# A change to a kernel

A Trainium2 kernel in raw Bass. Each change is traced through the code before it is run; then its result is given, and at the end why.

## The inputs

The reference program's inputs, by name, type and shape:

~~~text
x: float32 [8, 256, 256]
ctx_1024: float32 [8, 256, 256]
mask_BxS2_ff1: float32 [8, 256]
g_xattn: float32 [2]
g_ffn: float32 [2]
L0_ffn_Wg: float32 [256, 16]
L0_ffn_bg: float32 [16]
L0_ffn_W1: float32 [16, 256, 1024]
L0_ffn_b1: float32 [16, 1024]
L0_ffn_W2: float32 [16, 1024, 256]
L0_ffn_b2: float32 [16, 256]
L1_xattn_wq: float32 [256, 256]
L1_xattn_wk: float32 [256, 256]
L1_xattn_wv: float32 [256, 256]
L1_xattn_ln_gamma: float32 [256]
L1_xattn_ln_beta: float32 [256]
L1_xattn_dense_w: float32 [256, 256]
L1_xattn_dense_b: float32 [256]
L1_ffn_rn_g: float32 [256]
L1_ffn_rn_b: float32 [256]
L1_ffn_router_w: float32 [8, 256]
L1_ffn_router_b: float32 [8]
L1_ffn_ln_g: float32 [8, 256]
L1_ffn_ln_b: float32 [8, 256]
L1_ffn_w1: float32 [8, 256, 1024]
L1_ffn_b1: float32 [8, 1024]
L1_ffn_w2: float32 [8, 1024, 256]
L1_ffn_b2: float32 [8, 256]
~~~

## The kernel

This version passes the check below. Parts that the changes do not touch are left out, as marked.

~~~python
from contextlib import ExitStack
import numpy as np
import concourse.bass as bass
from concourse import mybir
F32, BF16, I32 = mybir.dt.float32, mybir.dt.bfloat16, mybir.dt.int32
ACT = mybir.ActivationFunctionType
ALU = mybir.AluOpType
AX = mybir.AxisListType
P = 128
B, S, D = 8, 256, 256
NT = B * S // P
H, DH = 16, 16
HU = 8
# ... lines 14 to 20 left out
    def __init__(self, c, reg=None):
        self.c, self.reg = c, reg
# ... lines 23 to 42 left out
def wait(e, sem, value):
    if not isinstance(value, int):
        e.wait_ge(sem, value)
        if e.engine in TICKS:
            e.sem_inc(TICKS[e.engine], 1)
    elif value > 0:
        e.wait_ge(sem, value)
LOOP_FROM, LOOPS = 3, 3
GROUPS = ((0, 2), (2, 4), (4, 8), (8, 12), (12, 16))
# ... lines 52 to 54 left out
def over_units(e, step, first=-2, last=NU + 2):
# ... lines 56 to 62 left out
def attention(nc, top, a, K):
    x_sb, ctx_sb, gates, identf = K["x"], K["ctx"], K["gates"], K["identf"]
    next_dve, next_pool, _, _ = K["ln_b"]
    x, ctx_in, g_x, g_f = a["x"], a["ctx_1024"], a["g_xattn"], a["g_ffn"]
    with ExitStack() as ctx:
        sb = lambda n, s, d: ctx.enter_context(nc.sbuf_tensor("a_" + n, s, d))
        ps = lambda n, s, d: ctx.enter_context(nc.psum_tensor(n, s, d))
        sem = top
# ... lines 71 to 97 left out
        s_g, s_tg = sem("s_g"), sem("s_tg")
        s_cst, s_ones = sem("s_cst"), sem("s_ones")
        s_st, s_rs, s_dv = sem("s_st"), sem("s_rs"), sem("s_dv")
# ... lines 101 to 108 left out
        block = ctx.enter_context(nc.Block())
        lin = K["lin"]
# ... lines 111 to 115 left out
        def _(e):
            def load(dst, src, i, s):
                t0, t1 = GROUPS[i]
                e.dma_start(dst[:, t0:t1, :], src.rearrange("b (c p) d -> p (b c) d", p=P)[:, t0:t1, :]).then_inc(s[i], 16)
# ... lines 120 to 160 left out
            over_units(e, step, -2, NU)
# ... lines 162 to 167 stand in the diff
            def cst(ins):
# ... lines 169 to 172 left out
            e.memset(x_sb[:, NT:, :], 0.0).then_inc(s_cst, 1)
# ... lines 174 to 264 left out
            def evac(m, g):
                k = m.times(2, g + 1)
                wait(e, s_pv, k)
                wait(e, s_ot, m.times(2, g))
                e.activation(ot[:], O[:, 0:S], ACT.Copy).then_inc(s_oe, 1)
# ... lines 270 to 487 left out
class Chain:
    def __init__(self, e, sem, count=0):
        self.e, self.sem, self.count = e, sem, count
    def __call__(self, ins):
        ins.then_inc(self.sem, 1)
        self.count += 1
        self.e.wait_ge(self.sem, self.count)
FF = 1024
NJ = FF // P
E0, CAP = 16, P
E1 = 8
TOK = B * S
PAIRS = 2 * TOK // P
SLOTS = PAIRS + E1 - 1
SKIP = 1 << 16
def clear_rows(e, table, K):
    for i in range(table.shape[0] // 1024):
        e.dma_start(table[i * 1024:(i + 1) * 1024, :].rearrange("(p c) d -> p c d", p=P),
                    K["zeros"][:].unsqueeze(1).to_broadcast([P, 8, D])).then_inc(K["s_zero"], 16)
        K["n_zero"] += 16
GT = 4
def layer_norm_rows(sem, name, x_sb, tmp, twice=False, eps=1e-5, before=None):
    stats, mv, vare, mhalf, rstd, nmr = tmp
    s_st, s_var, s_rs, s_nm, s_out = (sem(name + n) for n in ("_stats", "_var", "_rstd", "_nmr", "_out"))
    groups, powers = NT // GT, 2 if twice else 1
    order = [(g, 0) for g in range(groups)] if not twice else (
        [(0, 0)] + [v for g in range(1, groups) for v in ((g, 0), (g - 1, 1))] + [(groups - 1, 1)])
    cols = lambda g: slice(GT * g, GT * g + GT)
    done = [0]
    def dve(e, first=0, last=groups + powers - 1):
# ... lines 518 to 553 left out
    def pool(e, first=0, last=len(order) - 1):
# ... lines 555 to 570 left out
def first_max(c, e, lg, ne, mx, w, wm, oh, iw):
    sh = [P, NT, ne]
    c(e.tensor_reduce(mx, lg, axis=AX.X, op=ALU.max))
    c(e.tensor_tensor(w, lg, mx.unsqueeze(2).to_broadcast(sh), ALU.is_equal))
    c(e.tensor_tensor(w, w, iw, ALU.mult))
    c(e.tensor_reduce(wm, w, axis=AX.X, op=ALU.max))
    c(e.tensor_tensor(oh, w, wm.unsqueeze(2).to_broadcast(sh), ALU.is_equal))
def prefix_counts(e, counts, oh, ne, tri, ones):
    i = e.matmul(counts.rearrange("p t e -> p (t e)"), tri[:], oh[:].rearrange("p t e -> p (t e)"),
                 start=True, stop=True)
    for t in range(NT - 1):
        n = NT - 1 - t
# ... lines 583 to 589 stand in the diff
    AHEAD = GR - 2
    with ExitStack() as ctx:
        sb = lambda n, s, d: ctx.enter_context(nc.sbuf_tensor(pre + n, s, d))
        ps = lambda n, s, d: ctx.enter_context(nc.psum_tensor(pre + n, s, d))
        rows = sb("rows", [P, GR, D], F32)
        rT = sb("rT", [P, 2, 2, P], F32)
        hT = sb("hT", [P, 2, NJ, P], F32)
        col = sb("col", [P, 4, cols], F32)
        b2b = sb("b2b", [P, 4, D], F32)
        yo = sb("yo", [P, YR, D], F32)
        HP = [ps(f"HP{i}", [P, NJ, P], F32) for i in range(2)]
        Y = [ps(f"Y{i}", [P, 512], F32) for i in range(2)]
        T = [ps(f"T{i}", [P, 512], F32) for i in range(2)]
        turned, product = [t[:, 0:D] for t in T], [HP[1][:, 4 * i:4 * i + 4, :].rearrange("p a b -> p (a b)") for i in range(2)]
        s_rw = [sem(f"{pre}rw{i}") for i in range(GR)]
        s_in = [sem(f"{pre}in{i}") for i in range(4)]
        s_b2 = [sem(f"{pre}b2{i}") for i in range(4)]
        s_st = [sem(f"{pre}st{i}") for i in range(YR)]
        s_t, s_te, s_hp, s_h, s_d, s_y = (sem(pre + n) for n in ("t", "te", "hp", "h", "d", "y"))
        def landed(n, ring):
            return 16 * (n // ring + 1)
        with nc.Block() as block:
            @block.sync
            def _(e):
                def small(n):
                    r = n % 4
                    wait(e, s_h, 2 * (n - 4) + 2)
                    wait(e, s_te, n - 3)
                    wait(e, s_y, n - 3)
                    load_small(e, Unit(n), col[:, r], s_in[r], b2b[:, r], s_b2[r])
                def weights(n, second):
                    if ready <= n < tiles:
                        if second:
                            load(e, Unit(n), 1, w2[:, n % WR], s_w2[n % WR], lambda: wait(e, s_d, n - WR + 1))
                        else:
                            load(e, Unit(n), 0, w1[:, n % WR], s_w1[n % WR], lambda: wait(e, s_hp, 2 * (n - WR) + 2))
                small(0)
                small(1)
                for n in range(tiles):
                    weights(n + (WR - 1), False)
# ... lines 630 to 639 stand in the diff
                    wait(e, s_rw[n % GR], landed(n, GR))
                    wait(e, s_te, n - 1)
                    for k in range(2):
                        i = e.transpose(T[n % 2][:, P * k:P * k + P], rows[:, n % GR, P * k:P * k + P], K["identf"][:])
                    i.then_inc(s_t, 1)
                def up(n):
                    r = n % 2
                    wait(e, s_te, n + 1)
                    wait(e, s_w1[n % WR], landed(n, WR))
                    for j in range(NJ):
                        if j % 4 == 0:
                            wait(e, s_h, 2 * (n - 2) + j // 4 + 1)
                        for k in range(2):
                            i = e.matmul(HP[r][:, j, :], w1[:, n % WR, k, P * j:P * j + P], rT[:, r, k, :],
                                         start=(k == 0), stop=(k == 1))
                        if j % 4 == 3:
                            i.then_inc(s_hp, 1)
                def down(n):
                    r = n % 2
                    wait(e, s_w2[n % WR], landed(n, WR))
                    wait(e, s_y, n - 1)
                    for j in range(NJ):
                        if j % 4 == 0:
                            wait(e, s_h, 2 * n + j // 4 + 1)
                        i = e.matmul(Y[r][:, 0:D], hT[:, r, j, :], w2[:, n % WR, j, :], start=(j == 0), stop=(j == NJ - 1))
                    i.then_inc(s_d, 1)
# ... lines 666 to 680 left out
            def _(e):
                if side is not None:
                    side.scalar_head(e, turned, product)
                for n in range(tiles):
                    r = n % 2
                    wait(e, s_in[n % 4], landed(n, 4))
                    wait(e, s_d, n - 1)
                    for j in range(NJ):
                        if j % 4 == 0:
                            wait(e, s_hp, 2 * n + j // 4 + 1)
                        i = e.activation(hT[:, r, j, :], HP[r][:, j, :], func, bias=col[:, n % 4, j:j + 1])
                        if j % 4 == 3:
# ... lines 693 to 714 stand in the diff
                    if n >= YR:
                        e.wait_ge(s_st[n % YR], landed(n - YR, YR))
                    e.tensor_tensor(yo[:, n % YR], Y[n % 2][:, 0:D], b2b[:, n % 4], ALU.add).then_inc(s_y, 1)
                evac(0)
                for n in range(tiles + 1):
                    if n + 1 < tiles:
                        evac(n + 1)
                    if side is not None:
# ... lines 723 to 730 stand in the diff
                    r = n % GR
                    wait(e, s_t, n - GR + 1)
                    e.indirect_dma_start(rows[:, r], None, rows_dram, bass.IndirectOffsetOnAxis(ap=table[:, n, 0:1], axis=0),
                                         bounds_check=TOK - 1, oob_is_err=False).then_inc(s_rw[r], 16)
                def store(n):
                    wait(e, s_y, n + 1)
                    e.indirect_dma_start(y_dram, bass.IndirectOffsetOnAxis(ap=table[:, n, 1:2], axis=0), yo[:, n % YR],
                                         None, bounds_check=y_dram.shape[0] - 1, oob_is_err=False).then_inc(s_st[n % YR], 16)
                for n in range(AHEAD):
                    fetch(n)
                for n in range(tiles + 1):
                    if n + AHEAD < tiles:
                        fetch(n + AHEAD)
                    if n >= 1:
                        store(n - 1)
                    if side is not None:
# ... lines 747 to 787 stand in the diff
    in_tile(rhs[:, :, 0, :])
    c(oh_pos, pos.unsqueeze(2).to_broadcast([P, NT, P]), place.unsqueeze(1).to_broadcast([P, NT, P]), ALU.is_equal)
def list_scaled(e, rhs, part, token_tile, s):
# ... lines 791 to 797 stand in the diff
        i = e.matmul(lists, oh_pos[:, t, :], rhs[:, t].rearrange("p a n -> p (a n)"), start=(first and t == 0),
                     stop=(last and t == NT - 1))
    return i
def list_table(c, e, table, lists, n, f, ii):
    used, part, tile = (lists[:, n * i:n * i + n] for i in range(3))
# ... lines 803 to 808 left out
def switch_layer(nc, sem, a, K):
    x_sb, gates = K["x"], K["gates"]
    with ExitStack() as ctx:
        sb = lambda n, s, d: ctx.enter_context(nc.sbuf_tensor("b_" + n, s, d))
        gk = K["gk0"]
        table = sb("table", [P, E0, 2], I32)
        b1T = sb("b1T", [P, E0 * NJ], F32)
        s_par, s_b1, s_rt, s_sc, s_sd = (sem("b_" + n) for n in ("par", "b1", "rt", "sc", "scaled"))
        lin = K["lin"]
        lin.place(ctx, nc)
        with ExitStack() as c2:
            sb2 = lambda n, s, d: c2.enter_context(nc.sbuf_tensor("b_" + n, s, d))
            ps2 = lambda n, s, d: c2.enter_context(nc.psum_tensor("b_" + n, s, d))
# ... lines 822 to 828 left out
            part, ttile = sb2("part", [P, NT], F32), sb2("ttile", [P, NT], F32)
# ... lines 830 to 834 left out
            TB = 2
# ... lines 836 to 838 left out
            L = ps2("L", [P, 512], F32)
            C = ps2("C", [P, 512], F32)
# ... lines 841 to 847 left out
            with nc.Block() as block:
                @block.sync
                def _(e):
# ... lines 851 to 859 left out
                    e.wait_ge(s_sc, 16 * (NT // GT))
                    e.wait_ge(K["s_zero"], K["n_zero"])
                @block.gpsimd
                def _(e):
                    e.iota(iw[:], pattern=[[0, NT], [-1, E0]], base=E0, channel_multiplier=0,
                           allow_small_or_imprecise_dtypes=True).then_inc(s_io, 1)
# ... lines 866 to 872 stand in the diff
                        e.wait_ge(s_te, u + 1)
# ... lines 874 to 943 left out
        def load(e, n, second, dst, s, free):
            free()
            load_w0(e, a, n, second, dst, s)
# ... lines 947 to 954 stand in the diff
    else:
        src = a["L0_ffn_W1"].rearrange("e (k p) f -> p (e k) f", p=P)[:, bass.ds(n.times(2), 2), :]
# ... lines 957 to 960 left out
class KeysValues:
    def __init__(self, a, sb, sem, K, rows):
        self.a, self.K, self.key = a, K, rows
# ... lines 964 to 1003 left out
        sb = lambda n, s: ctx.enter_context(nc.sbuf_tensor("kv_" + n, s, F32))
# ... lines 1005 to 1030 left out
    def project(self, e, first, end, turned, product, arrived=None):
# ... lines 1032 to 1133 left out
    x_sb, gates, lin = K["x"], K["gates"], K["lin"]
    wq, wd, db, gam, bet = lin.wq, lin.wd, lin.db, lin.gam, lin.bet
    with ExitStack() as ctx:
        sb = lambda n, s, d=F32: ctx.enter_context(nc.sbuf_tensor("c_" + n, s, d))
        ps = lambda n: ctx.enter_context(nc.psum_tensor("c_" + n, [P, 512], F32))
        y0 = sb("y0", [P, NT, D])
# ... lines 1140 to 1415 left out
def top2_layer(nc, sem, a, K, out):
    x_sb, gates = K["x"], K["gates"]
    N_COL = NJ + 4
# ... lines 1419 to 1429 stand in the diff
        def load(e, n, second, dst, s, free):
            x, new = entry(e, n, 0, E1 - 1), entry(e, n, 1, 1)
            if second:
                src = a["L1_ffn_w2"].rearrange("e (j p) d -> p (e j) d", p=P)[:, bass.ds(x * NJ, NJ), :]
            else:
                src = a["L1_ffn_w1"].rearrange("e (k p) f -> p (e k) f", p=P)[:, bass.ds(x * 2, 2), :]
            free()
            e.dma_start(dst, src, **({} if n.reg is None and n.c < 2 else {"cond": new})).then_inc(s, 16)
        def load_small(e, n, col, s_col, b2, s_b2):
            x = entry(e, n, 0, E1 - 1)
            e.dma_start(col, par[:, bass.ds(x, 1), :]).then_inc(s_col, 16)
            e.dma_start(b2, a["L1_ffn_b2"][bass.ds(x, 1), :].to_broadcast([P, D])).then_inc(s_b2, 16)
        with ExitStack() as c2:
            sb2 = lambda n, s, d=F32: c2.enter_context(nc.sbuf_tensor("d_" + n, s, d))
            ps2 = lambda n, s, d=F32: c2.enter_context(nc.psum_tensor("d_" + n, s, d))
            raw = sb2("raw", [R_END, P])
            colT = sb2("colT", [P, R_END])
# ... lines 1447 to 1456 stand in the diff
            sf = sb2("sf", [P, 2 * HALF, E1])
# ... lines 1458 to 1466 stand in the diff
            li = sb2("li", [P, SLOTS], I32)
            T = [ps2(f"T{i}", [P, 2, 2, P]) for i in range(4)]
            L, C, G = ps2("L", [P, 512]), ps2("C", [P, 512]), ps2("G", [P, 512])
            Lv = L[:, 0:NT * E1].rearrange("p (t e) -> p t e", e=E1)
# ... lines 1471 to 1478 stand in the diff
                    half = lambda n: a["L1_ffn_" + n].rearrange("e (k i) -> (e k) i", i=P)
# ... lines 1480 to 1482 left out
                    e.dma_start(raw[R_W:R_RG, :], half("router_w")).then_inc(s_par, 16)
# ... lines 1484 to 1508 stand in the diff
                        e.wait_ge(s_te, u + 1)
# ... lines 1510 to 1514 left out
                    e.transpose(G[:, 0:R_END], raw[:], K["identf"][0:R_END, 0:R_END]).then_inc(s_cl, 1)
                    e.wait_ge(s_cl, 2)
                    for u in range(NT // 2):
# ... lines 1518 to 1522 left out
                        i.then_inc(s_t, 1)
# ... lines 1524 to 1527 left out
                    e.wait_ge(s_r2, AT_BOTH)
# ... lines 1529 to 1539 stand in the diff
                    e.activation(colT[:], G[:, 0:R_END], ACT.Copy).then_inc(s_cl, 1)
                    e.wait_ge(s_cl, 2)
# ... lines 1542 to 1552 stand in the diff
                    e.wait_ge(s_cl, 2)
                    for dst, r0, n in ((0, R_B1, NJ), (NJ, R_G, 2), (NJ + 2, R_B, 2)):
                        e.tensor_copy(par[:, :, dst:dst + n], colT[:, r0:r0 + n * E1].rearrange("p (e n) -> p e n", n=n)).then_inc(s_cl, 1)
                    for u in range(NT // 2):
                        e.wait_ge(s_t, u + 1)
                        wait(e, s_l, u - 3)
                        for k in range(2):
                            i = e.tensor_scalar(xT[:, u % 4, :, k, :], T[u % 4][:, :, k, :], colT[:, R_RG + k:R_RG + k + 1],
                                                colT[:, R_RB + k:R_RB + k + 1], ALU.mult, ALU.add)
                        i.then_inc(s_te, 1)
                    e.wait_ge(s_l, NT // 2)
# ... lines 1564 to 1583 stand in the diff
                    c(e.tensor_copy(tf, i8[:, 1, :]))
                    c(e.tensor_tensor_scan(endt, one8, tf, 0.0, ALU.mult, ALU.add))
# ... lines 1586 to 1590 left out
                    c(e.tensor_scalar(es[:, 0, :], es[:, 0, :], float(E1 - 1), None, ALU.min))
                    c(e.memset(es[:, 1, 0:2], 1.0))
# ... lines 1593 to 1620 stand in the diff
    K["w2"] = ctx.enter_context(nc.sbuf_tensor(pre + "down", [P, tiles, NJ, D], F32))
    K["s_w1"] = [sem(f"{pre}up{i}") for i in range(tiles)]
    K["s_w2"] = [sem(f"{pre}down{i}") for i in range(tiles)]
    K["w_ready"] = 0
    return ctx
class Phase:
    def __init__(self, nc):
        self.nc, self.held = nc, []
# ... lines 1629 to 1637 left out
def program(nc, a, out):
    with ExitStack() as ctx:
        sb = lambda n, s, d: ctx.enter_context(nc.sbuf_tensor(n, s, d))
        sem = lambda n: ctx.enter_context(nc.semaphore(n))
        K = {"x": sb("x_sb", [P, NT + 2, D], F32), "ctx": sb("ctx_sb", [P, NT + 2, D], F32),
             "gates": sb("gates", [P, 8], F32)}
        for q in (mybir.EngineType.Pool, mybir.EngineType.SP):
            TICKS[q] = ctx.enter_context(nc.semaphore(f"tick_{len(TICKS)}"))
        K["identf"] = sb("identf", [P, P], F32)
# ... lines 1647 to 1650 left out
                   sb("mhalf", [P, NT], F32), sb("rstd", [P, NT + 2], F32),
                   sb("nmr", [P, NT + 2], F32))
# ... lines 1653 to 1659 stand in the diff
        tmp = (sb("stats2", [P, NT, 6], F32), sb("mv2", [P, NT, 2], F32), sb("vare2", [P, NT], F32), K["ln"][3],
               sb("rstd2", [P, NT], F32), sb("nmr2", [P, NT], F32))
        rows = sb("rows_sb", [P, NT, D], F32)
        K["lin"] = KeysValues(a, sb, sem, K, rows)
        K["ln_b"] = layer_norm_rows(sem, "b_ln", K["x"], tmp)
        K["ln_d"] = layer_norm_rows(sem, "d_ln", K["x"], tmp, twice=True), rows
# ... lines 1666 to 1691 left out
~~~

## The check

Each version is built for the chip and then run in the instruction-level simulator with its race detector on. The run must end, and the outputs must be finite and agree with the reference within bounds. A version can fail by a data race, a semaphore race, a deadlock, NaN or inf, wrong values, a read of memory that it has not written, or a refusal by the build. The simulator fills memory that was never written with NaN and refuses most reads of bytes that still belong to an earlier tile. The race detector takes semaphore waits and drains, with what follows from them, as order. Queue order serves between TensorE's matmuls and transposes, except in the row-tile case below; on another engine it does not order a compute instruction's write after an earlier compute instruction's read, whatever the distance. It also counts as data races, when nothing orders them, two engines on one PSUM bank and 32-partition quadrant, reads included; two matmuls from different row tiles of one tiling mode into one bank and quadrant; and two Pool instructions in which different Q7 cores both read or both write the same 16 partitions, the cores being counted from each operand's start partition. A wait on an engine's compute instruction covers its earlier compute instructions. Most reads of SBUF or PSUM bytes last written under another tensor's name are refused, padding included.

## Change 1, to the kernel above

~~~diff
--- before.py
+++ after.py
@@ -162,6 +162,7 @@
             e.wait_ge(s_q6[NU % 4], 96 * (NU // 4 + 1))
             e.wait_ge(s_zr, 1)
             clear_rows(e, K["y0"], K)
+            clear_rows(e, K["firsts"], K)
         @block.gpsimd
         def _(e):
             c = [0]
@@ -583,7 +584,7 @@
         i = e.matmul(counts[:, t + 1:NT, :], ones[:], oh[:, t:t + 1, :].to_broadcast([P, n, ne]),
                      start=False, stop=True, skip_group_check=True)
     return i
-def expert_tiles(nc, sem, pre, K, tiles, rows_dram, y_dram, table, func, cols, affine, load, load_small, then=None, side=None):
+def expert_tiles(nc, sem, pre, K, tiles, rows_dram, y_dram, table, func, cols, load, load_small, side=None):
     w1, w2, s_w1, s_w2, ready = K["w1"], K["w2"], K["s_w1"], K["s_w2"], K["w_ready"]
     WR = len(s_w1)
     GR, YR = 8, 4
@@ -630,10 +631,6 @@
                     weights(n + (WR - 2), True)
                     if n + 2 < tiles:
                         small(n + 2)
-                if then is not None:
-                    for r in range(YR):
-                        e.wait_ge(s_st[r], 16 * ((tiles - 1 - r) // YR + 1))
-                    then.load(e)
             @block.tensor
             def _(e):
                 def turn_rows(n):
@@ -693,22 +690,13 @@
                             i.then_inc(s_h, 1)
                     if side is not None:
                         side.scalar(e, n)
-                if then is not None:
-                    then.store(e)
             @block.vector
             def _(e):
                 def evac(n):
                     r = n % 2
                     wait(e, s_t, n + 1)
                     wait(e, s_hp, 2 * (n - 2) + 2)
-                    if affine:
-                        wait(e, s_in[n % 4], landed(n, 4))
-                        for k in range(2):
-                            i = e.tensor_scalar(rT[:, r, k, :], T[r][:, P * k:P * k + P], col[:, n % 4, NJ + k:NJ + k + 1],
-                                                col[:, n % 4, NJ + 2 + k:NJ + 3 + k], ALU.mult, ALU.add)
-                    else:
-                        i = e.tensor_copy(rT[:, r].rearrange("p k t -> p (k t)"), T[r][:, 0:2 * P])
-                    i.then_inc(s_te, 1)
+                    e.tensor_copy(rT[:, r].rearrange("p k t -> p (k t)"), T[r][:, 0:2 * P]).then_inc(s_te, 1)
                 def out(n):
                     wait(e, s_d, n + 1)
                     wait(e, s_b2[n % 4], landed(n, 4))
@@ -723,8 +711,6 @@
                         side.vector(e, n, Y[1][:, 0:D])
                     if n >= 1:
                         out(n - 1)
-                if then is not None:
-                    then.add(e)
             @block.gpsimd
             def _(e):
                 def fetch(n):
@@ -747,41 +733,206 @@
                         side.pool(e, n)
                 for r in range(YR):
                     e.wait_ge(s_st[r], 16 * ((tiles - 1 - r) // YR + 1))
-class AddRows:
-    def __init__(self, ctx, nc, sem, y_dram, weights, x_sb, out):
-        self.y_dram, self.weights, self.x_sb, self.out = y_dram, weights, x_sb, out
-        self.yg = ctx.enter_context(nc.sbuf_tensor("yg", [P, len(weights), NT, D], F32))
-        self.s_g = [sem(f"yg{i}") for i in range(NT // 2)]
-        self.s_c, self.s_o = sem("yg_sum"), sem("yg_out")
-    def load(self, e):
-        n = len(self.weights)
-        for u in range(NT // 2):
-            for k in range(n):
-                e.dma_start(self.yg[:, k, 2 * u:2 * u + 2, :],
-                            self.y_dram.rearrange("(k t p) d -> p (k t) d", k=n, p=P)[:, NT * k + 2 * u:NT * k + 2 * u + 2, :]
-                            ).then_inc(self.s_g[u], 16)
-    def add(self, e):
-        n = len(self.weights)
-        for t in range(NT):
-            if t % 2 == 0:
-                e.wait_ge(self.s_g[t // 2], 16 * n)
-            for k in range(n):
-                if k:
-                    e.wait_ge(self.s_c, t * n + k)
-                e.scalar_tensor_tensor(self.x_sb[:, t, :], self.yg[:, k, t, :], self.weights[k][:, t:t + 1],
-                                       self.x_sb[:, t, :], ALU.mult, ALU.add).then_inc(self.s_c, 1)
-    def store(self, e):
-        for t in range(0, NT, 2):
-            e.wait_ge(self.s_c, (t + 2) * len(self.weights))
-            e.dma_start(self.out.rearrange("b (c p) d -> p (b c) d", p=P)[:, t:t + 2, :], self.x_sb[:, t:t + 2, :]
-                        ).then_inc(self.s_o, 16)
-        e.wait_ge(self.s_o, 16 * (NT // 2))
+def top2_tiles(nc, sem, K, table, cols, load, load_small, out, s_gt):
+    w1, w2, s_w1, s_w2, ready = K["w1"], K["w2"], K["s_w1"], K["s_w2"], K["w_ready"]
+    WR, tiles = len(s_w1), SLOTS
+    GR, YR, FR = 8, 4, 4
+    AHEAD = GR - 3
+    outs = out.rearrange("b s d -> (b s) d")
+    with ExitStack() as ctx:
+        sb = lambda n, s: ctx.enter_context(nc.sbuf_tensor("e1_" + n, s, F32))
+        ps = lambda n, s: ctx.enter_context(nc.psum_tensor("e1_" + n, s, F32))
+        rows = sb("rows", [P, GR, 2 * D])
+        rT = sb("rT", [P, 2, 2, P])
+        hT = sb("hT", [P, 2, NJ, P])
+        col = sb("col", [P, 4, cols])
+        b2b = sb("b2b", [P, 4, D])
+        gate = sb("gate", [P, 4, 1])
+        yo = sb("yo", [P, YR, D])
+        first = sb("first", [P, FR, D])
+        fo = sb("fo", [P, FR, D])
+        HP = [ps(f"HP{i}", [P, NJ, P]) for i in range(2)]
+        Y = [ps(f"Y{i}", [P, 512]) for i in range(2)]
+        T = [ps(f"T{i}", [P, 512]) for i in range(2)]
+        s_rw = [sem(f"e1_rw{i}") for i in range(GR)]
+        s_in = [sem(f"e1_in{i}") for i in range(4)]
+        s_b2 = [sem(f"e1_b2{i}") for i in range(4)]
+        s_g = [sem(f"e1_g{i}") for i in range(4)]
+        s_fs = [sem(f"e1_fs{i}") for i in range(YR)]
+        s_fg = [sem(f"e1_fg{i}") for i in range(FR)]
+        s_os = [sem(f"e1_os{i}") for i in range(FR)]
+        s_t, s_te, s_hp, s_h, s_d, s_b, s_y, s_sum, s_f, s_z = (
+            sem("e1_" + n) for n in ("t", "te", "hp", "h", "d", "b", "y", "sum", "f", "z"))
+        def landed(n, ring):
+            return 16 * (n // ring + 1)
+        with nc.Block() as block:
+            @block.sync
+            def _(e):
+                def small(n):
+                    r = n % 4
+                    wait(e, s_h, 2 * (n - 4) + 2)
+                    wait(e, s_te, n - 3)
+                    wait(e, s_b, n - 3)
+                    load_small(e, Unit(n), col[:, r], s_in[r], b2b[:, r], s_b2[r])
+                def weights(n, second):
+                    if ready <= n < tiles:
+                        if second:
+                            load(e, Unit(n), 1, w2[:, n % WR], s_w2[n % WR], lambda: wait(e, s_d, n - WR + 1))
+                        else:
+                            load(e, Unit(n), 0, w1[:, n % WR], s_w1[n % WR], lambda: wait(e, s_hp, 2 * (n - WR) + 2))
+                small(0)
+                small(1)
+                for n in range(tiles):
+                    weights(n + (WR - 1), False)
+                    weights(n + (WR - 2), True)
+                    if n + 2 < tiles:
+                        small(n + 2)
+            @block.tensor
+            def _(e):
+                def turn_rows(n):
+                    wait(e, s_rw[n % GR], landed(n, GR))
+                    wait(e, s_te, n - 1)
+                    for k in range(2):
+                        i = e.transpose(T[n % 2][:, P * k:P * k + P], rows[:, n % GR, P * k:P * k + P], K["identf"][:])
+                    i.then_inc(s_t, 1)
+                def up(n):
+                    r = n % 2
+                    wait(e, s_te, n + 1)
+                    wait(e, s_w1[n % WR], landed(n, WR))
+                    for j in range(NJ):
+                        if j % 4 == 0:
+                            wait(e, s_h, 2 * (n - 2) + j // 4 + 1)
+                        for k in range(2):
+                            i = e.matmul(HP[r][:, j, :], w1[:, n % WR, k, P * j:P * j + P], rT[:, r, k, :],
+                                         start=(k == 0), stop=(k == 1))
+                        if j % 4 == 3:
+                            i.then_inc(s_hp, 1)
+                def down(n):
+                    r = n % 2
+                    wait(e, s_w2[n % WR], landed(n, WR))
+                    wait(e, s_b, n - 1)
+                    for j in range(NJ):
+                        if j % 4 == 0:
+                            wait(e, s_h, 2 * n + j // 4 + 1)
+                        i = e.matmul(Y[r][:, 0:D], hT[:, r, j, :], w2[:, n % WR, j, :], start=(j == 0), stop=(j == NJ - 1))
+                    i.then_inc(s_d, 1)
+                turn_rows(0)
+                for n in range(tiles + 1):
+                    if n < tiles:
+                        up(n)
+                    if n + 1 < tiles:
+                        turn_rows(n + 1)
+                    if n >= 1:
+                        down(n - 1)
+            @block.scalar
+            def _(e):
+                for n in range(tiles):
+                    r = n % 2
+                    wait(e, s_in[n % 4], landed(n, 4))
+                    wait(e, s_d, n - 1)
+                    for j in range(NJ):
+                        if j % 4 == 0:
+                            wait(e, s_hp, 2 * n + j // 4 + 1)
+                        i = e.activation(hT[:, r, j, :], HP[r][:, j, :], ACT.Gelu, bias=col[:, n % 4, j:j + 1])
+                        if j % 4 == 3:
+                            i.then_inc(s_h, 1)
+            @block.vector
+            def _(e):
+                def evac(n):
+                    r = n % 2
+                    wait(e, s_t, n + 1)
+                    wait(e, s_hp, 2 * (n - 2) + 2)
+                    wait(e, s_in[n % 4], landed(n, 4))
+                    for k in range(2):
+                        i = e.tensor_scalar(rT[:, r, k, :], T[r][:, P * k:P * k + P], col[:, n % 4, NJ + k:NJ + k + 1],
+                                            col[:, n % 4, NJ + 2 + k:NJ + 3 + k], ALU.mult, ALU.add)
+                    i.then_inc(s_te, 1)
+                def result(n):
+                    r = n % YR
+                    wait(e, s_d, n + 1)
+                    wait(e, s_b2[n % 4], landed(n, 4))
+                    if n >= YR:
+                        e.wait_ge(s_fs[r], landed(n - YR, YR))
+                    e.tensor_tensor(yo[:, r], Y[n % 2][:, 0:D], b2b[:, n % 4], ALU.add).then_inc(s_b, 1)
+                    e.wait_ge(s_g[n % 4], landed(n, 4))
+                    e.wait_ge(s_b, n + 1)
+                    e.tensor_scalar(yo[:, r], yo[:, r], gate[:, n % 4, 0:1], None, ALU.mult).then_inc(s_y, 1)
+                def total(n):
+                    r = n % FR
+                    if n >= FR:
+                        e.wait_ge(s_os[r], landed(n - FR, FR))
+                    e.wait_ge(s_y, n + 1)
+                    e.tensor_tensor(fo[:, r], yo[:, n % YR], rows[:, n % GR, D:2 * D], ALU.add).then_inc(s_sum, 1)
+                    e.wait_ge(s_fg[r], landed(n, FR))
+                    e.wait_ge(s_sum, n + 1)
+                    e.tensor_tensor(fo[:, r], fo[:, r], first[:, r], ALU.add).then_inc(s_f, 1)
+                e.memset(first[:], 0.0).then_inc(s_z, 1)
+                e.memset(gate[:], 0.0).then_inc(s_z, 1)
+                evac(0)
+                for n in range(tiles + 2):
+                    if n + 1 < tiles:
+                        evac(n + 1)
+                    if 2 <= n <= tiles:
+                        total(n - 2)
+                    if 1 <= n <= tiles:
+                        result(n - 1)
+                    if n == tiles + 1:
+                        total(n - 2)
+            @block.gpsimd
+            def _(e):
+                by = lambda n, i: bass.IndirectOffsetOnAxis(ap=table[:, n, i:i + 1], axis=0)
+                def fetch(n):
+                    r = n % GR
+                    wait(e, s_t, n - GR + 1)
+                    wait(e, s_f, n - GR + 1)
+                    e.indirect_dma_start(rows[:, r], None, K["rows2"], by(n, 0), bounds_check=TOK - 1, oob_is_err=False
+                                         ).then_inc(s_rw[r], 16)
+                def fetch_gate(n):
+                    wait(e, s_y, n - 3)
+                    e.indirect_dma_start(gate[:, n % 4], None, K["gate2"], by(n, 1), bounds_check=2 * TOK - 1, oob_is_err=False
+                                         ).then_inc(s_g[n % 4], 16)
+                def fetch_first(n):
+                    r = n % FR
+                    for m in range(max(0, n - YR), n):
+                        e.wait_ge(s_fs[m % YR], landed(m, YR))
+                    wait(e, s_f, n - FR + 1)
+                    e.indirect_dma_start(first[:, r], None, K["firsts"], by(n, 2), bounds_check=TOK - 1, oob_is_err=False
+                                         ).then_inc(s_fg[r], 16)
+                def store_first(n):
+                    e.wait_ge(s_y, n + 1)
+                    e.indirect_dma_start(K["firsts"], by(n, 1), yo[:, n % YR], None, bounds_check=TOK - 1, oob_is_err=False
+                                         ).then_inc(s_fs[n % YR], 16)
+                def store_total(n):
+                    e.wait_ge(s_f, n + 1)
+                    e.indirect_dma_start(outs, by(n, 2), fo[:, n % FR], None, bounds_check=TOK - 1, oob_is_err=False
+                                         ).then_inc(s_os[n % FR], 16)
+                for n in range(AHEAD):
+                    fetch(n)
+                e.wait_ge(s_z, 2)
+                e.wait_ge(s_gt, 16)
+                fetch_gate(0)
+                fetch_gate(1)
+                for n in range(tiles + 2):
+                    if n + AHEAD < tiles:
+                        fetch(n + AHEAD)
+                    if 1 <= n <= tiles:
+                        if n + 1 < tiles:
+                            fetch_gate(n + 1)
+                        fetch_first(n - 1)
+                        store_first(n - 1)
+                    if n >= 2:
+                        store_total(n - 2)
+                for r in range(YR):
+                    e.wait_ge(s_fs[r], 16 * ((tiles - 1 - r) // YR + 1))
+                for r in range(FR):
+                    e.wait_ge(s_os[r], 16 * ((tiles - 1 - r) // FR + 1))
 def number_rows(e, place, part, ttile, k, s):
     for dst, pattern, base, mul in ((place, [[1, P]], 0, 0), (part, [[0, NT]], 0, 1), (ttile, [[1, NT]], k * NT, 0)):
         e.iota(dst[:], pattern=pattern, base=base, channel_multiplier=mul, allow_small_or_imprecise_dtypes=True).then_inc(s, 1)
 def store_rows(e, rows_dram, src, s_ln, s):
     for g in range(NT // GT):
-        e.wait_ge(s_ln, GT * g + GT)
+        if s_ln is not None:
+            e.wait_ge(s_ln, GT * g + GT)
         e.dma_start(rows_dram.rearrange("(t p) d -> p t d", p=P)[:, GT * g:GT * g + GT, :], src[:, GT * g:GT * g + GT, :]
                     ).then_inc(s, 16)
 def list_operands(c, oh_pos, rhs, pos, in_tile, place):
@@ -791,7 +942,7 @@
     if part is not None:
         e.activation(rhs[:, :, 1, :], rhs[:, :, 0, :], ACT.Copy, scale=part[:, 0:1]).then_inc(s, 1)
     else:
-        e.tensor_tensor(rhs[:, :, 2, :], rhs[:, :, 0, :], token_tile[:].unsqueeze(2).to_broadcast([P, NT, rhs.shape[3]]),
+        e.tensor_tensor(rhs[:, :, 2, :], rhs[:, :, 0, :], token_tile.unsqueeze(2).to_broadcast([P, NT, rhs.shape[3]]),
                         ALU.mult).then_inc(s, 1)
 def list_products(e, lists, oh_pos, rhs, first, last):
     for t in range(NT):
@@ -866,7 +1017,7 @@
                     number_rows(e, place, part, ttile, 0, s_io)
                     lin.unstage(e)
                     e.wait_ge(s_rt, 1)
-                    list_scaled(e, rhs, None, ttile, s_sd)
+                    list_scaled(e, rhs, None, ttile[:], s_sd)
                 @block.tensor
                 def _(e):
                     def logits(u):
@@ -947,8 +1098,7 @@
         def load_small(e, n, col, s_col, b2, s_b2):
             e.dma_start(col, b1T[:, bass.ds(n.times(NJ), NJ)]).then_inc(s_col, 16)
             e.dma_start(b2, a["L0_ffn_b2"][bass.ds(n.times(1), 1), :].to_broadcast([P, D])).then_inc(s_b2, 16)
-        expert_tiles(nc, sem, "e0_", K, E0, K["rows"], K["y0"], table, ACT.Relu, NJ, False, load, load_small,
-                     side=lin)
+        expert_tiles(nc, sem, "e0_", K, E0, K["rows"], K["y0"], table, ACT.Relu, NJ, load, load_small, side=lin)
 def load_w0(e, a, n, second, dst, s):
     if second:
         src = a["L0_ffn_W2"].rearrange("e (j p) d -> p (e j) d", p=P)[:, bass.ds(n.times(NJ), NJ), :]
@@ -1419,11 +1569,11 @@
     R_B1, R_G, R_B, R_W, R_RG, R_RB, R_END = 0, 64, 80, 96, 112, 114, 116
     with ExitStack() as ctx:
         sb = lambda n, s, d=F32: ctx.enter_context(nc.sbuf_tensor("d_" + n, s, d))
-        gk = [sb(f"gk{i}", [P, NT]) for i in range(2)]
-        table = sb("table", [P, SLOTS, 2], I32)
+        table = sb("table", [P, SLOTS, 3], I32)
         par = sb("par", [P, E1, N_COL])
         etab = sb("etab", [P, 2, SLOTS], I32)
         s_par, s_rt, s_sc, s_et = sem("d_par"), sem("d_rt"), sem("d_sc"), sem("d_et")
+        s_od, s_gc, s_gt = sem("d_od"), sem("d_gc"), sem("d_gt")
         s_sd = [sem("d_scaled_act"), sem("d_scaled_pool")]
         def entry(e, n, k, top):
             return e.value_load(etab[0:1, k, bass.ds(n.times(1), 1)], min_val=0, max_val=top)
@@ -1447,10 +1597,13 @@
             rb = sb2("rb", [P, E1])
             xT = sb2("xT", [P, 4, 2, 2, P])
             lg, w, iw, cb = (sb2(n, [P, NT, E1]) for n in ("lg", "w", "iw", "cb"))
-            oh = [sb2(f"oh{i}", [P, NT, E1]) for i in range(2)]
+            ohs, w2 = sb2("ohs", [P, 2, NT, E1]), sb2("w2", [P, 2, NT, E1])
+            oh = [ohs[:, i] for i in range(2)]
             both = sb2("both", [P, NT, E1], BF16)
             asum = sb2("asum", [P, E1], BF16)
-            t1 = sb2("t1", [P, 8, NT])
+            t1 = sb2("t1", [P, 12, NT])
+            later, order, high = (sb2(n, [P, 2, NT]) for n in ("later", "order", "high"))
+            gcat, gT = sb2("gcat", [P, 2, NT]), sb2("gT", [2 * NT, P])
             t8 = sb2("t8", [P, 6, E1])
             i8 = sb2("i8", [P, 2, E1], I32)
             HALF = (SLOTS + 1) // 2
@@ -1458,9 +1611,9 @@
             sg = sb2("sg", [P, SLOTS, E1])
             es = sb2("es", [P, 2, SLOTS])
             place = sb2("place", [P, P])
-            part, ttile = sb2("part", [P, NT]), [sb2(f"ttile{i}", [P, NT]) for i in range(2)]
-            si = sb2("si", [P, 2, NT], I32)
-            stl, spos = sb2("stl", [P, 2, NT]), sb2("spos", [P, 2, NT])
+            part, ttile = sb2("part", [P, NT]), [sb2("ttile0", [P, NT])]
+            si, sj = sb2("si", [P, 2, NT], I32), sb2("sj", [P, 2, NT], I32)
+            s1, stl, spos = (sb2(n, [P, 2, NT]) for n in ("s1", "stl", "spos"))
             ohp = [sb2(f"ohp{i}", [P, NT, P], BF16) for i in range(2)]
             rhs = [sb2(f"rhs{i}", [P, NT, 3, SLOTS], BF16) for i in range(2)]
             lf = sb2("lf", [P, 2, SLOTS])
@@ -1471,8 +1624,8 @@
             Cv = C[:, 0:NT * E1].rearrange("p (t e) -> p t e", e=E1)
             (ln_dve, ln_pool, ln_act, s_ln), z = K["ln_d"]
             s_t, s_te, s_l, s_cn, s_ex, s_r2, s_io, s_cl = (sem("d_" + n) for n in ("t", "te", "l", "cn", "ex", "r2", "io", "cl"))
-            N_PAR, N_IO = 16 * 7, 6
-            AT_BOTH, AT_DIFF = 15, 16
+            N_PAR, N_IO = 16 * 7, 5
+            AT_BOTH, AT_DIFF, AT_LATER, AT_GATES = 15, 16, 6, 8
             with nc.Block() as block:
                 @block.sync
                 def _(e):
@@ -1484,25 +1637,27 @@
                     e.dma_start(raw[R_RG:R_RB, :], a["L1_ffn_rn_g"].rearrange("(k i) -> k i", i=P)).then_inc(s_par, 16)
                     e.dma_start(raw[R_RB:R_END, :], a["L1_ffn_rn_b"].rearrange("(k i) -> k i", i=P)).then_inc(s_par, 16)
                     e.dma_start(rb[:], a["L1_ffn_router_b"].rearrange("(o n) -> o n", o=1).to_broadcast([P, E1])).then_inc(s_par, 16)
-                    store_rows(e, K["rows"], z, s_ln, s_sc)
+                    store_rows(e, K["rows2"][:, D:2 * D], x_sb, None, s_sc)
+                    store_rows(e, K["rows2"][:, 0:D], z, s_ln, s_sc)
                     e.wait_ge(s_et, 1)
                     for n in range(2):
                         load(e, Unit(n), 0, K["w1"][:, n], K["s_w1"][n], lambda: None)
                         load(e, Unit(n), 1, K["w2"][:, n], K["s_w2"][n], lambda: None)
-                    e.wait_ge(s_sc, 16 * (NT // GT))
+                    e.wait_ge(s_gc, 2)
+                    e.dma_start(K["gate2"].rearrange("(o p) d -> o (p d)", p=P), gT[:]).then_inc(s_gt, 16)
+                    e.wait_ge(s_sc, 32 * (NT // GT))
                 @block.gpsimd
                 def _(e):
                     e.iota(iw[:], pattern=[[0, NT], [-1, E1]], base=E1, channel_multiplier=0,
                            allow_small_or_imprecise_dtypes=True).then_inc(s_io, 1)
                     number_rows(e, place, part, ttile[0], 0, s_io)
-                    e.iota(ttile[1][:], pattern=[[1, NT]], base=NT, channel_multiplier=0,
-                           allow_small_or_imprecise_dtypes=True).then_inc(s_io, 1)
                     e.iota(sf[:], pattern=[[1, HALF], [HALF, 2], [0, E1]], base=0, channel_multiplier=0,
                            allow_small_or_imprecise_dtypes=True).then_inc(s_io, 1)
                     ln_pool(e)
+                    e.wait_ge(s_od, AT_LATER)
                     for k in range(2):
-                        e.wait_ge(s_rt, 2 * k + 1)
-                        list_scaled(e, rhs[k], None, ttile[k], s_sd[1])
+                        e.wait_ge(s_rt, k + 1)
+                        list_scaled(e, rhs[k], None, later[:, k, :], s_sd[1])
                 @block.tensor
                 def _(e):
                     def logits(u):
@@ -1529,11 +1684,13 @@
                     prefix_counts(e, Cv, both, E1, K["tri"], K["onesb"])
                     e.matmul(G[:, 256:256 + E1], K["onesb"][:], asum[:], start=True, stop=True).then_inc(s_cn, 1)
                     for k in range(2):
-                        e.wait_ge(s_rt, 2 * k + 2)
+                        e.wait_ge(s_rt, k + 3)
                         for q in range(2):
                             e.wait_ge(s_sd[q], k + 1)
                         i = list_products(e, L[:, 256:256 + 3 * SLOTS], ohp[k], rhs[k], k == 0, k == 1)
                     i.then_inc(s_cn, 1)
+                    e.wait_ge(s_od, AT_GATES)
+                    e.transpose(G[0:2 * NT, 0:P], gcat[:].rearrange("p o t -> p (o t)"), K["identf"][:]).then_inc(s_gc, 1)
                 @block.scalar
                 def _(e):
                     e.wait_ge(s_cl, 1)
@@ -1542,11 +1699,13 @@
                     for t in range(NT):
                         ln_act(e, t, z)
                     e.wait_ge(s_r2, AT_DIFF)
-                    e.activation(t1[:, 5, :], t1[:, 4, :], ACT.Exp).then_inc(s_ex, 1)
-                    e.wait_ge(s_io, 6)
+                    e.activation(t1[:, 4, :], t1[:, 3, :], ACT.Exp).then_inc(s_ex, 1)
+                    e.wait_ge(s_io, N_IO)
                     for k in range(2):
-                        e.wait_ge(s_rt, 2 * k + 1)
+                        e.wait_ge(s_rt, k + 1)
                         list_scaled(e, rhs[k], part, None, s_sd[0])
+                    e.wait_ge(s_gc, 1)
+                    e.activation(gT[:], G[0:2 * NT, 0:P], ACT.Copy).then_inc(s_gc, 1)
                 @block.vector
                 def _(e):
                     ln_dve(e)
@@ -1564,20 +1723,21 @@
                     e.wait_ge(s_io, N_IO)
                     e.wait_ge(s_par, N_PAR)
                     c = Chain(e, s_r2)
-                    m1, m2, wm, s1, dif, ed, pp = (t1[:, i, :] for i in range(7))
+                    m1, m2, wm, dif, ed, pp, ga, gb = (t1[:, i, :] for i in range(8))
                     tf, endt, base, one8 = (t8[:, i, :] for i in range(4))
                     sh = [P, NT, E1]
                     c(e.tensor_tensor(lg[:], Lv, rb[:].unsqueeze(1).to_broadcast([P, NT, E1]), ALU.add))
-                    first_max(c, e, lg[:], E1, m1, w[:], wm, oh[0][:], iw[:])
-                    c(e.scalar_tensor_tensor(lg[:], oh[0][:], -3.0e38, lg[:], ALU.mult, ALU.add))
-                    first_max(c, e, lg[:], E1, m2, w[:], wm, oh[1][:], iw[:])
-                    c(e.tensor_tensor(both[:], oh[0][:], oh[1][:], ALU.add))
+                    first_max(c, e, lg[:], E1, m1, w[:], wm, oh[0], iw[:])
+                    c(e.scalar_tensor_tensor(lg[:], oh[0], -3.0e38, lg[:], ALU.mult, ALU.add))
+                    first_max(c, e, lg[:], E1, m2, w[:], wm, oh[1], iw[:])
+                    c(e.tensor_tensor(both[:], oh[0], oh[1], ALU.add))
                     c(e.memset(one8, 1.0))
                     with nc.allow_low_precision("counts of at most 16"):
                         c(e.tensor_reduce(asum[:], both[:].rearrange("p t e -> p e t"), axis=AX.X, op=ALU.add))
                     assert c.count == AT_BOTH
                     c(e.tensor_tensor(dif, m2, m1, ALU.subtract))
                     assert c.count == AT_DIFF
+                    o = Chain(e, s_od)
                     e.wait_ge(s_cn, 1)
                     c(e.tensor_scalar(i8[:, 0, :], G[:, 256:256 + E1], float(P - 1), None, ALU.add))
                     c(e.tensor_scalar(i8[:, 1, :], i8[:, 0, :], 7, None, ALU.logical_shift_right))
@@ -1593,28 +1753,43 @@
                     c(e.tensor_tensor(es[:, 1, 2:SLOTS], es[:, 0, 2:SLOTS], es[:, 0, 0:SLOTS - 2], ALU.not_equal))
                     e.tensor_copy(etab[:], es[:]).then_inc(s_et, 1)
                     r = Chain(e, s_rt)
+                    sh2 = [P, NT, SLOTS]
+                    c(e.tensor_tensor(w2[:], ohs[:], cb[:].unsqueeze(1).to_broadcast([P, 2, NT, E1]), ALU.mult))
+                    c(e.tensor_reduce(s1[:], w2[:], axis=AX.X, op=ALU.add))
+                    c(e.tensor_copy(si[:], s1[:]))
+                    c(e.tensor_scalar(sj[:], si[:], 7, None, ALU.logical_shift_right))
+                    c(e.tensor_copy(stl[:], sj[:]))
+                    r(e.tensor_tensor(rhs[0][:, :, 0, :], stl[:, 0, :].unsqueeze(2).to_broadcast(sh2),
+                                      sf[:, 0:SLOTS, 0].unsqueeze(1).to_broadcast(sh2), ALU.is_equal))
+                    o(e.tensor_scalar(high[:], stl[:], float(HALF), None, ALU.is_ge))
+                    o(e.tensor_scalar(order[:], stl[:], 2.0, None, ALU.mult))
+                    o(e.scalar_tensor_tensor(order[:], high[:], -float(2 * HALF - 1), order[:], ALU.mult, ALU.add))
+                    for k, op in enumerate((ALU.is_gt, ALU.is_lt)):
+                        o(e.tensor_tensor(high[:, k, :], order[:, 0, :], order[:, 1, :], op))
+                    o(e.scalar_tensor_tensor(later[:], high[:], float(NT), ttile[0][:].unsqueeze(1).to_broadcast([P, 2, NT]),
+                                             ALU.mult, ALU.add))
+                    assert o.count == AT_LATER
+                    r(e.tensor_tensor(rhs[1][:, :, 0, :], stl[:, 1, :].unsqueeze(2).to_broadcast(sh2),
+                                      sf[:, 0:SLOTS, 0].unsqueeze(1).to_broadcast(sh2), ALU.is_equal))
+                    c(e.scalar_tensor_tensor(spos[:], stl[:], -float(P), s1[:], ALU.mult, ALU.add))
                     for k in range(2):
-                        c(e.tensor_tensor(w[:], cb[:], oh[k][:], ALU.mult))
-                        c(e.tensor_reduce(s1, w[:], axis=AX.X, op=ALU.add))
-                        c(e.tensor_copy(si[:, 0, :], s1))
-                        c(e.tensor_scalar(si[:, 1, :], si[:, 0, :], 7, None, ALU.logical_shift_right))
-                        c(e.tensor_copy(stl[:, k, :], si[:, 1, :]))
-                        c(e.scalar_tensor_tensor(spos[:, k, :], stl[:, k, :], -float(P), s1, ALU.mult, ALU.add))
-                        sh2 = [P, NT, SLOTS]
-                        list_operands(lambda o, x, y, op: r(e.tensor_tensor(o, x, y, op)), ohp[k][:], rhs[k], spos[:, k, :],
-                                      lambda o: r(e.tensor_tensor(o, stl[:, k, :].unsqueeze(2).to_broadcast(sh2),
-                                                                  sf[:, 0:SLOTS, 0].unsqueeze(1).to_broadcast(sh2), ALU.is_equal)),
-                                      place[:])
+                        r(e.tensor_tensor(ohp[k][:], spos[:, k, :].unsqueeze(2).to_broadcast([P, NT, P]),
+                                          place[:].unsqueeze(1).to_broadcast([P, NT, P]), ALU.is_equal))
                     e.wait_ge(s_ex, 1)
                     c(e.tensor_scalar(pp, ed, 1.0, None, ALU.add))
                     c(e.reciprocal(pp, pp))
-                    c(e.tensor_scalar(gk[0][:], pp, gates[:, 7:8], None, ALU.mult))
-                    c(e.tensor_tensor(gk[1][:], gk[0][:], ed, ALU.mult))
+                    c(e.tensor_scalar(ga, pp, gates[:, 7:8], None, ALU.mult))
+                    c(e.tensor_tensor(gb, ga, ed, ALU.mult))
+                    for k in range(2):
+                        c(e.tensor_tensor(pp, ga, high[:, 1 - k, :], ALU.mult))
+                        c(e.tensor_tensor(dif, gb, high[:, k, :], ALU.mult))
+                        o(e.tensor_tensor(gcat[:, k, :], pp, dif, ALU.add))
+                    assert o.count == AT_GATES
                     e.wait_ge(s_cn, 2)
                     list_table(c, e, table, L[:, 256:256 + 3 * SLOTS], SLOTS, lf, li[:])
+                    c(e.tensor_scalar(table[:, :, 2], table[:, :, 1], TOK, None, ALU.bitwise_xor))
         K["w_ready"] = 2
-        expert_tiles(nc, sem, "e1_", K, SLOTS, K["rows"], K["y1"], table, ACT.Gelu, N_COL, True, load, load_small,
-                     AddRows(ctx, nc, sem, K["y1"], gk, x_sb, out))
+        top2_tiles(nc, sem, K, table, N_COL, load, load_small, out, s_gt)
 def expert_weights(nc, sem, pre, K, tiles):
     ctx = ExitStack()
     K["w1"] = ctx.enter_context(nc.sbuf_tensor(pre + "up", [P, tiles, 2, FF], F32))
@@ -1653,7 +1828,9 @@
         K["gk0"] = sb("gk0", [P, NT], F32)
         K["rows"] = nc.dram_tensor("rows", [TOK, D], F32, kind="Internal").ap()
         K["y0"] = nc.dram_tensor("y0", [TOK, D], F32, kind="Internal").ap()
-        K["y1"] = nc.dram_tensor("y1", [2 * TOK, D], F32, kind="Internal").ap()
+        K["rows2"] = nc.dram_tensor("rows2", [TOK, 2 * D], F32, kind="Internal").ap()
+        K["firsts"] = nc.dram_tensor("firsts", [TOK, D], F32, kind="Internal").ap()
+        K["gate2"] = nc.dram_tensor("gate2", [2 * TOK, 1], F32, kind="Internal").ap()
         K["s_zero"] = sem("s_zero")
         K["n_zero"] = 0
         K["zeros"] = sb("zeros", [P, D], F32)
~~~

### Trace

1. The hunks in order.
 - The attention sync block also clears `firsts` (DRAM).
 - `expert_tiles` loses `affine` and `then`; `AddRows` goes.
 - `top2_tiles` is new: rings `rows` (8 x 512 columns), `gate`, `yo`, `first`, `fo`, 42 semaphores, 8 banks.
 - `store_rows` takes `s_ln=None`; `list_scaled` takes an AP.
 - `top2_layer`: `table` has 3 columns; `ohs`, `w2`, `later`, `order`, `high`, `gcat`, `gT`, `sj` are new; `s_od`, `s_gc`, `s_gt` are new; bank G is reused for a gate transpose.
 - `program` gets `rows2`, `firsts`, `gate2` in place of `y1`.

2. Clearing `firsts`. Two more DMAs add 32 to `s_zero`, and `K["n_zero"]` rises with them at build time. `e.wait_ge(K["s_zero"], K["n_zero"])` in `switch_layer` is built later, so it covers both.

3. Removed parts. With `then` gone, the sync waits on `s_st` go, but Pool keeps its own final loop on `s_st`. Layer 0 never used `then` or `affine`, and its `tensor_copy` still increments `s_te`.

4. Counts in `top2_layer`. iotas: iw 1, `number_rows` 3, `sf` 1, so `N_IO` = 5. Chain `c`: 1 + 5 + 1 + 5 + 1 + 1 + 1 = 15, then 16. Chain `o`: `high` 1, `order` 2 and 3, two comparisons 4 and 5, `later` 6; two `gcat` writes reach 8. `s_rt`: rhs0 1, rhs1 2, ohp 3 and 4. TensorE waits `k + 3`, ScalarE and Pool `k + 1`, Pool also for `s_od` 6. All fit.

5. Is the order formula right? SLOTS = 39, HALF = 20. `sf` puts tile i + 20j at slot 2i + j. For tile 20: 40 - 39 = 1; for tile 19: 38. Correct. A token's two experts differ, so its tiles differ, and exactly one of `high[:, 0]`, `high[:, 1]` is 1. `gcat[:, 0]` = ga*high[1] + gb*high[0] is the earlier choice's gate, and `gcat[:, 1]` the later's. Row o*16+t, column p of `gT` lands at 2048o + 128t + p, the index that `later` produces.

6. Column 2 is column 1 XOR 2048. An earlier entry (<2048) goes out of bounds for `by(n, 2)`; a later one becomes its token. Unused entries, if marked by `SKIP`, stay out of bounds either way. The body of `list_table` is left out.

7. Temporaries. `t1` unpacks with dif = 3 and ed = 4, matching the new ACT.Exp operands. `dif` and `pp` are rewritten after `s_ex`, and each chained instruction waits for the one before it.

8. Bank G. `G[0:2*NT, 0:P]` is written after `s_od` 8. The DVE read of `G[:, 256:...]` is earlier in chain `c`, and ScalarE's read of the raw transpose is behind `s_cl` 2, which TensorE awaited. ScalarE then reads after `s_gc` 1, while DVE reads bank L. No two engines are in G together.

9. Can `gT` be overwritten while its DMA reads it? The block waits for `s_sc` but not for `s_gt`, and `c2` frees `gT`. Offsets in `c2`: raw 512, colT 464, rb 32, xT 8192, four of 512, ohs 1024, w2 1024, both 256, asum 16, t1 768, three of 128, gcat 128: `gT` starts near 14848. If `e1_rows` starts at the same base, its slots are 2048 bytes, so `gT` falls in slot 7 (14336 to 16384). The fetches issued first fill slots 0 to 4, ending at 10240. `fetch(7)` comes in trip 2, after Pool's `e.wait_ge(s_gt, 16)`. The memsets of `first` and `gate` lie past 30000. Ordered on that layout; the allocator's placement itself is not printed.

10. `rows2`: x half 4 DMAs, z half 4, sum 128 = 32 * 4, awaited by sync. Each gather brings 512 columns; TensorE reads the first half, `total` the second. DVE has no `s_rw` wait, but `s_y` follows `s_d`, and TensorE waited for `s_rw` before that. Reuse: `fetch(8)` waits `s_t` 1 and `s_f` 1, covering both readers.

11. Rings on DVE. `result(4)` writes `yo[0]`: `s_fs[0]` 16 covers the store, and `total(0)` finished in trip 2, awaited through `s_sum`. The in-place gating waits `s_b`. `fo` waits `s_os`; `fetch_first(4)` waits `s_f` 1; `fetch_gate(4)` waits `s_y` 1. Gathers of `first` and `gate` skip rows, but the memsets came first under `s_z` 2, so skipped rows hold finite values, never stored from `fo` nor used where valid.

12. DRAM `firsts`. `fetch_first(n)` waits for stores n-4 to n-1, older ones having been awaited earlier, so a later choice finds its earlier product. `store_first(n)` then writes while that fetch may still read. Do they meet? Within a tile each token appears once, and earlier and later indices are disjoint; `store_first(n+1)` likewise writes tokens that tile n does not read as later. If indirect accesses counted as the whole tensor, this would race; yet the passing `expert_tiles` lets `store(n)` and `store(n+1)` write `y_dram` unordered, which speaks for actual rows.

13. Deadlock, trip n on Pool. `fetch(n+5)` needs totals to n-3, done in DVE trip n-1 with `fetch_first(n-3)` of Pool trip n-2. `store_first(n-1)` needs `result(n-1)` in DVE trip n, behind `total(n-2)`, whose fetch was in Pool trip n-1; its gate was fetched in trip n-2 (trip 1: prefetched). `down(n-1)` needs rows n+1, long issued. Last: DVE trip 39 does total 37 and result 38; trip 40 does total 38, and Pool's trip 40 stores it. No cycle.

14. Semaphore reuse. `store_first(n)` follows `result(n)`, which waited for `s_fs` of n-4; `fetch_first(n+4)` follows `s_f` n+1, hence the `s_fg` wait. One increment per slot is in flight.

15. Space and operands. New rings total 43216 bytes against 59584 before with `yg`. HP takes 4 banks, Y 2, T 2: eight. Broadcast operands are SBUF, the transpose writes 32 partitions of fp32. `bitwise_xor` with an integer immediate is an integer operation on int32, and the Trainium skill says such bit operations pass raw bits exactly.

16. Weighing. No printed line yields a certain fault. The riskiest accesses are the unwaited `gT` DMA, closed by `e.wait_ge(s_gt, 16)` before slot 7 is fetched, and the `firsts` gather beside the same tile's scatter, closed by disjoint rows and the `s_fs` loop. A pass is forecast; a data race is the most likely alternative.

Verdict before the run: it passes the check (chance of passing: 73 in 100).

### Result

The version passed the check. It also gave the right result on a Trainium2 chip.

## Why change 1 passed

A near version produced NaN or inf:

~~~text
NonfiniteError: firsts has 14080 nan elements, 100% of the runs that the gather moves
~~~

From that version to this one (the hunks that bear on the fault; 11 others are left out):

~~~diff
--- before.py
+++ after.py
@@ -163,4 +163,5 @@
             e.wait_ge(s_zr, 1)
             clear_rows(e, K["y0"], K)
+            clear_rows(e, K["firsts"], K)
         @block.gpsimd
         def _(e):
@@ -1737,7 +1739,4 @@
                     assert c.count == AT_DIFF
                     o = Chain(e, s_od)
-                    for k, op in enumerate((ALU.is_lt, ALU.is_gt)):
-                        o(e.tensor_tensor(later[:, k, :], wms[0][:], wms[1][:], op))
-                        o(e.scalar_tensor_tensor(later[:, k, :], later[:, k, :], float(NT), ttile[0][:], ALU.mult, ALU.add))
                     e.wait_ge(s_cn, 1)
                     c(e.tensor_scalar(i8[:, 0, :], G[:, 256:256 + E1], float(P - 1), None, ALU.add))
@@ -1755,16 +1754,26 @@
                     e.tensor_copy(etab[:], es[:]).then_inc(s_et, 1)
                     r = Chain(e, s_rt)
+                    sh2 = [P, NT, SLOTS]
+                    c(e.tensor_tensor(w2[:], ohs[:], cb[:].unsqueeze(1).to_broadcast([P, 2, NT, E1]), ALU.mult))
+                    c(e.tensor_reduce(s1[:], w2[:], axis=AX.X, op=ALU.add))
+                    c(e.tensor_copy(si[:], s1[:]))
+                    c(e.tensor_scalar(sj[:], si[:], 7, None, ALU.logical_shift_right))
+                    c(e.tensor_copy(stl[:], sj[:]))
+                    r(e.tensor_tensor(rhs[0][:, :, 0, :], stl[:, 0, :].unsqueeze(2).to_broadcast(sh2),
+                                      sf[:, 0:SLOTS, 0].unsqueeze(1).to_broadcast(sh2), ALU.is_equal))
+                    o(e.tensor_scalar(high[:], stl[:], float(HALF), None, ALU.is_ge))
+                    o(e.tensor_scalar(order[:], stl[:], 2.0, None, ALU.mult))
+                    o(e.scalar_tensor_tensor(order[:], high[:], -float(2 * HALF - 1), order[:], ALU.mult, ALU.add))
+                    for k, op in enumerate((ALU.is_gt, ALU.is_lt)):
+                        o(e.tensor_tensor(high[:, k, :], order[:, 0, :], order[:, 1, :], op))
+                    o(e.scalar_tensor_tensor(later[:], high[:], float(NT), ttile[0][:].unsqueeze(1).to_broadcast([P, 2, NT]),
+                                             ALU.mult, ALU.add))
+                    assert o.count == AT_LATER
+                    r(e.tensor_tensor(rhs[1][:, :, 0, :], stl[:, 1, :].unsqueeze(2).to_broadcast(sh2),
+                                      sf[:, 0:SLOTS, 0].unsqueeze(1).to_broadcast(sh2), ALU.is_equal))
+                    c(e.scalar_tensor_tensor(spos[:], stl[:], -float(P), s1[:], ALU.mult, ALU.add))
                     for k in range(2):
-                        c(e.tensor_tensor(w[:], cb[:], oh[k][:], ALU.mult))
-                        c(e.tensor_reduce(s1, w[:], axis=AX.X, op=ALU.add))
-                        c(e.tensor_copy(si[:, 0, :], s1))
-                        c(e.tensor_scalar(si[:, 1, :], si[:, 0, :], 7, None, ALU.logical_shift_right))
-                        c(e.tensor_copy(stl[:, k, :], si[:, 1, :]))
-                        c(e.scalar_tensor_tensor(spos[:, k, :], stl[:, k, :], -float(P), s1, ALU.mult, ALU.add))
-                        sh2 = [P, NT, SLOTS]
-                        list_operands(lambda o, x, y, op: r(e.tensor_tensor(o, x, y, op)), ohp[k][:], rhs[k], spos[:, k, :],
-                                      lambda o: r(e.tensor_tensor(o, stl[:, k, :].unsqueeze(2).to_broadcast(sh2),
-                                                                  sf[:, 0:SLOTS, 0].unsqueeze(1).to_broadcast(sh2), ALU.is_equal)),
-                                      place[:])
+                        r(e.tensor_tensor(ohp[k][:], spos[:, k, :].unsqueeze(2).to_broadcast([P, NT, P]),
+                                          place[:].unsqueeze(1).to_broadcast([P, NT, P]), ALU.is_equal))
                     e.wait_ge(s_ex, 1)
                     c(e.tensor_scalar(pp, ed, 1.0, None, ALU.add))
~~~

The easiest place to break is the meaning of "first". `fetch_first` gathers, for `total` to add, a product that an earlier slot must already have stored. `sf`, with its pattern `[[1, HALF], [HALF, 2], [0, E1]]` and HALF = 20, puts tile i + 20j at slot 2i + j, so tile 20 runs at slot 1 and tile 5 at slot 10.

The passing version ranks the two choices by slot: `order` = 2·tile, less 39 where tile ≥ 20. Its comparisons fill `high` and then `later`. The waits on `s_fs` in `fetch_first` then cover every earlier store.

The near version ranked by expert instead: `o(e.tensor_tensor(later[:, k, :], wms[0][:], wms[1][:], op))`. Higher experts own higher tiles, yet tiles from 20 on are interleaved with low ones. A token in tiles 5 and 20 would be gathered at slot 1, nine slots before its store. `firsts` was not cleared either, so such rows were unwritten and the simulator fills those with NaN. The message fits: 14080 = 55 × 256, so 55 whole rows, all NaN. The slot is not named; an early odd one is likely.

Clearing alone would likely give finite wrong sums, and the order alone should suffice; neither was run. The rule comes from the code and the message.

The trace in hindsight. Step 5 decided it: it works out the slot of tiles 19 and 20 and shows that exactly one `high` is 1. Step 12 adds the `s_fs` waits. Step 16 names other hazards as riskiest (for the `firsts` gather, the same tile's scatter), so the point that broke the near version is closed but not singled out.

Step 13 is false in a detail: "fetched in trip n-2 (trip 1: prefetched)". For trip 2 the gate is gate 1, also prefetched by `fetch_gate(1)` before the loop; trip 0 fetches none. The deadlock argument stands.

Step 6 rests on the left-out part of `list_table`, and step 9 on an assumed layout. The pass settles for the check the doubt of step 12 over whole-tensor races.

To carry over. When one indirect DMA gathers what another scattered in an earlier loop trip, check that "earlier" is computed from the order in which the slots run, not from an index that the slot table permutes.
